# A change to a kernel

A Trainium2 kernel in raw Bass. Each change is traced through the code before it is run; then its result is given, and at the end why.

## The reference

~~~python
import numpy as np
import jax
import jax.numpy as jnp
def _softmax(x, axis=-1):
    return jax.nn.softmax(x, axis=axis)
def _gelu(x):
    return jax.nn.gelu(x, approximate=True)
def _silu(x):
    return jax.nn.silu(x)
def _sigmoid(x):
    return jax.nn.sigmoid(x)
def _layernorm(x, axis=-1, eps=1e-05):
    m = jnp.mean(x, axis=axis, keepdims=True)
    v = jnp.var(x, axis=axis, keepdims=True)
    return (x - m) / jnp.sqrt(v + eps)
def _scatter_add(tgt, idx, src, axis=0):
    return tgt.at[idx].add(src)
def _segment_sum(src, seg, n):
    return jax.ops.segment_sum(src, seg, n)
kernel_name = 'mk_recurrent_d1_jaxref_r8_319757'
def setup_inputs(seed: int=0):
    np.random.seed(seed)
    _w = jnp.asarray
    def _L0_attn_setup():
        import jax, jax.numpy as jnp
        import numpy as np
        D_MODEL = 128
        N_SCALES = 2
        R_MIN, R_MAX = (0.9, 0.999)
        TH_MIN, TH_MAX = (0.01, 1.0)
        B, S, D_IN = (4, 512, 128)
        D_PER = D_MODEL // N_SCALES
        def _scan_op(q_i, q_j):
            a_i, b_i = q_i
            a_j, b_j = q_j
            return (a_i * a_j, a_j * b_i + b_j)
        key = jax.random.key(seed)
        ks = jax.random.split(key, 16)
        scale = 1.0 / np.sqrt(D_IN)
        inp = {'x': jax.random.normal(ks[0], (B, S, D_IN), jnp.float32)}
        k = 1
        for i in range(N_SCALES):
            inp[f'W_re{i}'] = jax.random.normal(ks[k], (D_IN, D_PER), jnp.float32) * scale
            k += 1
            inp[f'b_re{i}'] = jnp.zeros((D_PER,), jnp.float32)
            inp[f'W_im{i}'] = jax.random.normal(ks[k], (D_IN, D_PER), jnp.float32) * scale
            k += 1
            inp[f'b_im{i}'] = jnp.zeros((D_PER,), jnp.float32)
        inp['W_gate'] = jax.random.normal(ks[k], (D_MODEL, D_MODEL), jnp.float32) * (1.0 / np.sqrt(D_MODEL))
        inp['b_gate'] = jnp.zeros((D_MODEL,), jnp.float32)
        return inp
    _L0_attn_in = _L0_attn_setup()
    def _L0_ffn_setup():
        import jax, jax.numpy as jnp
        import numpy as np
        B, T, D = (1, 128, 128)
        E, S, H = (8, 2, 512)
        key = jax.random.key(seed)
        kx, kg, k1, k2, k3 = jax.random.split(key, 5)
        X = jax.random.normal(kx, (B, T, D), jnp.float32)
        Wg = jax.random.normal(kg, (D, E), jnp.float32) * 0.02
        bg = jnp.zeros((E,), jnp.float32)
        W1 = jax.random.normal(k1, (E, D, H), jnp.float32) * 0.02
        W3 = jax.random.normal(k3, (E, D, H), jnp.float32) * 0.02
        W2 = jax.random.normal(k2, (E, H, D), jnp.float32) * 0.02
        return {'X': X, 'Wg': Wg, 'bg': bg, 'W1': W1, 'W2': W2, 'W3': W3}
    _L0_ffn_in = _L0_ffn_setup()
    _d = {'L0_attn_x': _L0_attn_in['x'], 'L0_attn_W_re0': _L0_attn_in['W_re0'], 'L0_attn_b_re0': _L0_attn_in['b_re0'], 'L0_attn_W_im0': _L0_attn_in['W_im0'], 'L0_attn_b_im0': _L0_attn_in['b_im0'], 'L0_attn_W_re1': _L0_attn_in['W_re1'], 'L0_attn_b_re1': _L0_attn_in['b_re1'], 'L0_attn_W_im1': _L0_attn_in['W_im1'], 'L0_attn_b_im1': _L0_attn_in['b_im1'], 'L0_attn_W_gate': _L0_attn_in['W_gate'], 'L0_attn_b_gate': _L0_attn_in['b_gate'], 'L0_ffn_Wg': _L0_ffn_in['Wg'], 'L0_ffn_bg': _L0_ffn_in['bg'], 'L0_ffn_W1': _L0_ffn_in['W1'], 'L0_ffn_W2': _L0_ffn_in['W2'], 'L0_ffn_W3': _L0_ffn_in['W3']}
    _x0 = _d['L0_attn_x']
    _d['L0_attn_x'] = jax.random.normal(jax.random.fold_in(jax.random.key(seed), 1), (16, 256, 128), dtype=_x0.dtype)
    del _x0
    return _d
def reference(L0_attn_x, L0_attn_W_re0, L0_attn_b_re0, L0_attn_W_im0, L0_attn_b_im0, L0_attn_W_re1, L0_attn_b_re1, L0_attn_W_im1, L0_attn_b_im1, L0_attn_W_gate, L0_attn_b_gate, L0_ffn_Wg, L0_ffn_bg, L0_ffn_W1, L0_ffn_W2, L0_ffn_W3):
    def _L0_attn_ref(x, W_re0, b_re0, W_im0, b_im0, W_re1, b_re1, W_im1, b_im1, W_gate, b_gate):
        import jax, jax.numpy as jnp
        import numpy as np
        D_MODEL = 128
        N_SCALES = 2
        R_MIN, R_MAX = (0.9, 0.999)
        TH_MIN, TH_MAX = (0.01, 1.0)
        B, S, D_IN = (4, 512, 128)
        D_PER = D_MODEL // N_SCALES
        def _scan_op(q_i, q_j):
            a_i, b_i = q_i
            a_j, b_j = q_j
            return (a_i * a_j, a_j * b_i + b_j)
        r_vals = np.linspace(R_MAX, R_MIN, N_SCALES)
        th_vals = np.linspace(TH_MIN, TH_MAX, N_SCALES)
        Ws = [(W_re0, b_re0, W_im0, b_im0), (W_re1, b_re1, W_im1, b_im1)]
        h_scales = []
        for i in range(N_SCALES):
            r = float(r_vals[i])
            theta = float(th_vals[i])
            a_c = np.complex64(r * np.exp(1j * theta))
            W_re, b_re, W_im, b_im = Ws[i]
            b = (x @ W_re + b_re + 1j * (x @ W_im + b_im)).astype(jnp.complex64) * (1.0 - r)
            a = jnp.full(b.shape, a_c, dtype=jnp.complex64)
            _, h = jax.lax.associative_scan(_scan_op, (a, b), axis=1)
            h_scales.append(h.real)
        h = jnp.concatenate(h_scales, axis=-1)
        gate = jax.nn.sigmoid(h @ W_gate + b_gate)
        return gate * h
    def _L0_ffn_ref(X, Wg, bg, W1, W2, W3):
        import jax, jax.numpy as jnp
        import numpy as np
        B, T, D = (1, 128, 128)
        E, S, H = (8, 2, 512)
        logits = jnp.einsum('btd,de->bte', X, Wg) + bg
        topv, topi = jax.lax.top_k(logits, S)
        w = jax.nn.softmax(topv, axis=-1)
        xs = X[:, :, None, :] * w[..., None]
        out = X
        for e in range(E):
            h = jax.nn.silu(jnp.einsum('btsd,dh->btsh', xs, W1[e])) * jnp.einsum('btsd,dh->btsh', xs, W3[e])
            y = jnp.einsum('btsh,hd->btsd', h, W2[e])
            mask = (topi == e)[..., None]
            out = out + jnp.where(mask, y, 0.0).sum(axis=2)
        return out
    x = L0_attn_x
    xn = _layernorm(x, axis=-1)
    s = _L0_attn_ref(xn, L0_attn_W_re0, L0_attn_b_re0, L0_attn_W_im0, L0_attn_b_im0, L0_attn_W_re1, L0_attn_b_re1, L0_attn_W_im1, L0_attn_b_im1, L0_attn_W_gate, L0_attn_b_gate)
    g = _silu(_L0_ffn_ref(xn, L0_ffn_Wg, L0_ffn_bg, L0_ffn_W1, L0_ffn_W2, L0_ffn_W3))
    x = x + s * g
    return x
_drawn_inputs = setup_inputs
def setup_inputs(seed=0):
    import zlib
    import numpy as np
    out = dict(_drawn_inputs(seed))
    spreads = {'L0_attn_b_re0': (0.0, 0.8),
     'L0_attn_b_im0': (0.0, 0.8),
     'L0_attn_b_re1': (0.0, 0.8),
     'L0_attn_b_im1': (0.0, 0.8),
     'L0_attn_b_gate': (0.0, 0.8),
     'L0_ffn_bg': (0.0, 0.8)}
    factors = {'L0_attn_W_re0': 8.0,
     'L0_attn_W_im0': 8.0,
     'L0_attn_W_gate': 8.0,
     'L0_ffn_Wg': 8.0,
     'L0_ffn_W1': 8.0,
     'L0_ffn_W2': 8.0,
     'L0_ffn_W3': 8.0}
    for name, (base, spread) in spreads.items():
        noise = np.random.default_rng([zlib.crc32(name.encode()), seed]).standard_normal(out[name].shape)
        drawn = base * np.exp(spread * noise) if base else spread * noise
        out[name] = jnp.asarray(drawn.astype(out[name].dtype))
    for name, factor in factors.items():
        out[name] = (out[name] * factor).astype(out[name].dtype)
    return out
~~~

## The kernel

This version passes the check below. Parts that the changes do not touch are left out, as marked.

~~~python
from contextlib import ExitStack
import numpy as np
import concourse.bass as bass
import concourse.mybir as mybir
F32 = mybir.dt.float32
F32R = mybir.dt.float32r
BF16 = mybir.dt.bfloat16
I32 = mybir.dt.int32
U32 = mybir.dt.uint32
ALU = mybir.AluOpType
ACT = mybir.ActivationFunctionType
X = mybir.AxisListType.X
P = 128
B, S, D = 16, 256, 128
TOK = B * S
NT = TOK // P
E, K, HID = 8, 2, 512
NC = HID // P
SC = 2
DP = D // SC
UW = 2 * SC * DP
GT = 8
NG = NT // GT
GB = GT // 2
HT4 = GT // 2
ROWS = K * GT
# ... lines 27 to 32 left out
EC = 3 * NC
EW = EC * P
# ... lines 35 to 43 left out
YB = 4
# ... lines 45 to 53 left out
        for part, f in enumerate((powers.real, -powers.imag)):
# ... lines 55 to 72 left out
PLAN_AT = {1: 2, 2: 15, 3: 31}
REST_AT = {0: 0, 1: 6, 2: 20}
ROWS_EACH = 2
HALF = ROWS // 2
# ... lines 77 to 84 stand in the diff
    return STEPS.get(j, ())
def build(nc, x, w_re0, b_re0, w_im0, b_im0, w_re1, b_re1, w_im1, b_im1, w_gate, b_gate,
          w_g, b_g, w1, w2, w3, mix, mix_sums, out):
    rows_dram = nc.dram_tensor("rows_dram", (IDLE + P, ROW), F32).ap()
    y_dram = nc.dram_tensor("y_dram", (K * TOK, D), F32).ap()
    xn_dram = nc.dram_tensor("xn_dram", (TOK, D), F32).ap()
# ... lines 91 to 96 left out
    with ctx:
        def sb(name, shape, dt):
            return ctx.enter_context(nc.sbuf_tensor(name, shape, dt))
        def sem(name):
            return ctx.enter_context(nc.semaphore(name))
        ew = sb("ew", [P, E * EC, 2, P], F32R)
        pair = ew[:].rearrange("p c s d -> p (c s d)")[:, 0:K * NT * D].bitcast(F32).rearrange(
            "p (s n d) -> p s n d", s=K, d=D)
        stage = sb("stage", [P, 2 * EW], F32)
        silu = stage[:, 0:2 * HID].rearrange("p (k w) -> p k w", k=2)
        hid = stage[:, 2 * HID:4 * HID].rearrange("p (k w) -> p k w", k=2)
# ... lines 108 to 126 stand in the diff
        region = sb("region", [P, E], F32)
        keep_sum = sb("keep_sum", [P, E, GT + 1], F32)
        half_power = sb("half_power", [P, GT], F32)
        pad_row = sb("pad_row", [P, ROW], F32)
        PW = UW + E
        proj_hi, proj_lo = sb("proj_hi", [P, UW], F32R), sb("proj_lo", [P, UW], F32R)
        route_hi_lo = sb("route_hi_lo", [P, 2 * E], F32R)
# ... lines 134 to 142 stand in the diff
        gate_raw, tables = tables[:, 0:D], tables[:, D:]
        sums, tables = tables[0:2, 0:SC * S], tables[:, SC * S:]
        pbias, gbias_raw = tables[0:2, 0:D], tables[:, D:D + 1]
        stats = sb("stats", [P, GT, 6], F32)
# ... lines 147 to 149 left out
        rows = sb("rows", [P, ROWS, ROW], F32)
        slot_row = sb("slot_row", [P, 2, ROWS], U32)
# ... lines 152 to 163 left out
        count, avail, tile_end, jump, used, taken, hop = (
            sb(n, [1, E], F32) for n in ("count", "avail", "tile_end", "jump", "used", "taken", "hop"))
# ... lines 166 to 172 left out
        banks = [ctx.enter_context(nc.psum_tensor(f"bank{i}", [P, 512], F32)) for i in range(8)]
        a_bank, c_bank, hidt_bank = banks[0:3]
        y_bank, rt_bank = banks[3][:, 0:2 * D], banks[4][:, 0:P]
        xt_bank = [(banks[6], banks[0]), (banks[6], banks[7]), (banks[7], banks[7]), (banks[7], banks[7])]
        route_bank = [banks[4]] + [banks[7]] * (NG - 1)
# ... lines 178 to 180 left out
        h_bank = ht_bank = gate_bank = banks[5:7]
        u_bank = [banks[0:4]] + [(banks[5], banks[6], banks[5], banks[6])] * (NG - 1)
        PAIRS = (2, 3, 0, 1)
        consts_in, proj_in, mix_in = sem("consts_in"), sem("proj_in"), sem("mix_in")
# ... lines 185 to 195 stand in the diff
        xn_done = [sem(f"xn_done{k}") for k in range(2)]
        xt_ready, xt_hi_done, xt_lo_done = sem("xt_ready"), sem("xt_hi_done"), sem("xt_lo_done")
        logits_ready, route = sem("logits_ready"), sem("route")
        gap_done, turn_w_done, weight_done = sem("gap_done"), sem("turn_w_done"), sem("weight_done")
        prefix_done, pos_ready, idx_done = sem("prefix_done"), sem("pos_ready"), sem("idx_done")
        carry_done, count_ready, count_seen = sem("carry_done"), sem("count_ready"), sem("count_seen")
        ids_done, row_done = sem("ids_done"), sem("row_done")
        sent = [[sem(f"sent{q}_{half}") for half in range(2)] for q in range(NG)]
        planning, planned, pad_out = sem("planning"), sem("planned"), sem("pad_out")
        u_ready, u_hi_done, u_lo_done = sem("u_ready"), sem("u_hi_done"), sem("u_lo_done")
        h_ready, h_done = sem("h_ready"), sem("h_done")
        ht_ready, ht_hi_done, ht_lo_done = sem("ht_ready"), sem("ht_hi_done"), sem("ht_lo_done")
        gate_ready, tanh_done = sem("gate_ready"), sem("tanh_done")
        tanh_ready, gated_done = sem("tanh_ready"), sem("gated_done")
        row_in = [sem(f"row_in{k}") for k in range(TURN)]
        y_out = [sem(f"y_out{k}") for k in range(TURN)]
        rt_ready, rt_hi_done, rt_lo_done = sem("rt_ready"), sem("rt_hi_done"), sem("rt_lo_done")
        a_ready, silu_done = sem("a_ready"), sem("silu_done")
        c_ready, hid_done = sem("c_ready"), sem("hid_done")
        hidt_ready, hidt_hi_done, hidt_lo_done = sem("hidt_ready"), sem("hidt_hi_done"), sem("hidt_lo_done")
        y_ready, y_done = sem("y_ready"), sem("y_done")
        tail_in, stored = sem("tail_in"), sem("stored")
        pair_in = [sem(f"pair_in{c}") for c in range(CHUNKS)]
        pair_sum_done, sum_ready, silu2_done = sem("pair_sum_done"), sem("sum_ready"), sem("silu2_done")
        prod_done, res_done = sem("prod_done"), sem("res_done")
# ... lines 221 to 240 left out
        def _(sp):
            def normed(q):
                for half in range(2):
                    sp.wait_ge(xn_done[half], HT4 * (q + 1))
# ... lines 245 to 257 stand in the diff
                             w2[e].rearrange("(c p) d -> p c d", p=P)).then_inc(w_in[k], 16)
            def store_normed(q):
                normed(q)
                sp.dma_start(xn_tiles[:, q * GT:(q + 1) * GT, :], xn[q % 2]).then_inc(xn_out[q % 2], 16)
            sp.dma_start(x_in_sb[:, 0:HT4], x_tiles[:, 0:HT4, :]).then_inc(x_first, 16)
            tokens(0)
            sp.dma_start(g_bias[:], b_g.partition_broadcast(P)).then_inc(consts_in, 16)
            tokens(1)
            weights(0)
            sp.dma_start(sums, mix_sums).then_inc(consts_in, 16)
            for n, b in enumerate(b_proj):
                sp.dma_start(pbias[n % 2:n % 2 + 1, (n // 2) * DP:(n // 2 + 1) * DP],
# ... lines 270 to 283 stand in the diff
                    sp.wait_ge(made, 5)
                    sp.dma_start(rows_dram[IDLE:IDLE + P, :], pad_row[:]).then_inc(pad_out, 16)
                    sp.wait_ge(planned, 2 * NG + 1)
                    for start in loaded(mybir.EngineType.SP, 2 * J, E, IDLE - P):
                        sp.dma_start(rows_dram[bass.ds(start, P), :], pad_row[:]).then_inc(pad_out, 16)
                    sp.wait_ge(pad_out, 16 * (E + 1))
                sp.wait_ge(planned, 2 * (g + 1))
                for half in range(2):
                    sp.wait_ge(sent[g][half], 16 * HALF)
            def load_tail(part):
                n = slice(part * PART, (part + 1) * PART)
                if part == 0:
                    for k in range(2):
                        sp.wait_ge(xn_out[k], 16 * (NG // 2))
                    sp.wait_ge(row_done, ROWS * NG)
                    sp.wait_ge(gated_done, 2 * NG)
                    sp.wait_ge(gate_ready, 2 * NG)
                sp.dma_start(x_all[:, n, :], x_tiles[:, n, :]).then_inc(tail_in, 16)
                sp.dma_start(xn_all[:, n, :], xn_tiles[:, n, :]).then_inc(tail_in, 16)
            starts = []
            for j in range(J):
# ... lines 305 to 315 left out
                if j >= TURN:
                    sp.wait_ge(y_out[k], j // TURN * 16)
                sp.dma_start(row[:, k], rows_dram[bass.ds(starts[j], P), :]).then_inc(row_in[k], 16)
# ... lines 319 to 321 left out
            for c in range(CHUNKS):
                sp.wait_ge(res_done, c + 1)
# ... lines 324 to 327 left out
        def _(pool):
# ... lines 329 to 377 left out
            pool.iota(pad_row[:, D:ROW].bitcast(U32), [[0, 1]], base=DUMP, channel_multiplier=1).then_inc(made, 1)
# ... lines 379 to 408 left out
        def _(act):
            for n, w in enumerate(w_proj):
                act.dma_start(proj_raw[:, n * DP:(n + 1) * DP], w).then_inc(proj_in, 16)
            act.dma_start(proj_raw[:, UW:PW], w_g).then_inc(proj_in, 16)
            act.preload_act_table(ACT.Silu)
            act.dma_start(mix_raw, mix).then_inc(mix_in, 16)
            act.wait_ge(proj_in, 16 * 5)
# ... lines 416 to 423 stand in the diff
                    act.wait_ge(lay_ready, 3 * LAID.index(e) + m + 1)
                    at = e * EC + m * NC
                    act.activation(ew[:, at:at + NC, 1], banks[m][:].rearrange("p (c d) -> p c d", c=NC),
                                   ACT.Copy).then_inc(w_laid, 1)
            def normed(q, half):
                act.wait_ge(nmr_done, q + 1)
                if q > 1 and half == 0:
                    act.wait_ge(xn_out[q % 2], q // 2 * 16)
                for i in range(half * HT4, (half + 1) * HT4):
                    act.activation(xn[q % 2][:, i], x_of[q][:, i], ACT.Identity, bias=nmr[:, i:i + 1],
                                   scale=rstd[:, i:i + 1]).then_inc(xn_done[half], 1)
            def tokens_hi(q, half):
                act.wait_ge(xt_ready, q * 2 + half + 1)
                act.activation(xt_hi[:, half], xt_bank[q][half][:], ACT.Copy).then_inc(xt_hi_done, 1)
            def projection_hi(q, first):
                for n in range(first, first + 2):
                    act.wait_ge(u_ready, q * NC + n + 1)
# ... lines 441 to 453 stand in the diff
                    act.activation(ht_hi[:, half], ht_bank[half][:], ACT.Copy).then_inc(ht_hi_done, 1)
            def gate_tanh(q):
                for half in range(2):
# ... lines 457 to 465 left out
            def weighted_rows(q, first, end):
                if first == 0:
                    act.wait_ge(weight_done, q * 2 + 2)
                for n in range(first, end):
                    if q and n % HALF == 0:
                        act.wait_ge(sent[q - 1][n // HALF], 16 * HALF)
                    i, slot = n // K, n % K
                    act.activation(rows[:, n, 0:D], xn[q % 2][:, i], ACT.Copy,
                                   scale=weight[:, slot, i:i + 1]).then_inc(row_done, 1)
            def other_tables_hi():
# ... lines 476 to 523 stand in the diff
                    gate_tanh(q)
            def row_hi(j):
                act.wait_ge(rt_ready, j + 1)
                act.activation(rt_hi[:, j % 2], rt_bank, ACT.Copy).then_inc(rt_hi_done, 1)
            row_hi(0)
            row_hi(1)
            for j in range(J + 1):
# ... lines 531 to 537 left out
                if j >= 1:
                    act.wait_ge(hidt_ready, j)
                    act.activation(hidt_hi[:, (j - 1) % 2], hidt_bank[:], ACT.Copy).then_inc(hidt_hi_done, 1)
# ... lines 541 to 556 left out
            for c in range(CHUNKS):
# ... lines 558 to 560 left out
                act.activation(silu2[:, c % 2], banks[c][:], ACT.Silu).then_inc(silu2_done, 1)
        @block.vector
        def _(dve):
            def statistics(q, first, end):
                for i in range(first, end):
                    if i == (0 if q else HT4):
                        dve.wait_ge(x_in[q % 2], q // 2 * 16 + 16)
                    dve.bn_stats(stats[:, i], x_of[q][:, i]).then_inc(stats_done, 1)
# ... lines 569 to 572 left out
            def variance(q):
                dve.wait_ge(moments_done, q * GT + GT)
                dve.tensor_scalar(var_eps[:], moments[:, q % 2, :, 1], EPS, None, ALU.add).then_inc(var_done, 1)
            def shift_of_mean(q):
                dve.wait_ge(rstd_done, q + 1)
                if q:
                    dve.wait_ge(xn_done[1], HT4 * q)
                    if q > 1:
                        dve.wait_ge(xn_done[0], HT4 * q)
# ... lines 582 to 591 stand in the diff
                                  ALU.subtract).then_inc(xt_lo_done, 1)
            def projection_lo(q, first):
                for n in range(first, first + 2):
                    dve.wait_ge(u_hi_done, q * NC + n + 1)
# ... lines 596 to 601 stand in the diff
                    dve.tensor_tensor(ht_lo[:, half], ht_bank[half][:], ht_hi[:, half].bitcast(F32),
                                      ALU.subtract).then_inc(ht_lo_done, 1)
            def gated_out(q):
                for half in range(2):
                    dve.wait_ge(tanh_ready, q * 2 + half + 1)
                    dve.scalar_tensor_tensor(
# ... lines 608 to 610 left out
                        op0=ALU.add, op1=ALU.mult).then_inc(gated_done, 1)
# ... lines 612 to 615 left out
            def routing(q, n):
# ... lines 617 to 629 left out
                elif n in (3, 9):
                    if s:
                        if q:
                            dve.wait_ge(turn_w_done, q)
                        dve.tensor_tensor(gap[:], best[:, 1], best[:, 0], ALU.subtract).then_inc(gap_done, 1)
# ... lines 635 to 685 left out
            def planning_step(g, n):
# ... lines 687 to 718 left out
                elif n == 11:
                    dve.tensor_scalar(plan[:, at:at + tiles], plan_g[:, 0:tiles], base[:], float(IDLE),
                                      ALU.add, ALU.min).then_inc(planned, 1)
                elif n == 12:
                    dve.tensor_scalar(plan[:, J + at:J + at + tiles], plan_f[:, 1, 0:tiles], float(E - 1),
                                      float(2 * EW), ALU.min, ALU.mult).then_inc(planned, 1)
                elif last:
                    dve.tensor_tensor(plan[:, 2 * J:], count[:], region[0:1, :], ALU.add).then_inc(planned, 1)
            def plan_rest(g, n):
# ... lines 728 to 734 left out
                elif n == 2:
                    then(dve.tensor_tensor(used[:, 1:E], used[:, 1:E], taken[:, 0:E - 1], ALU.subtract))
                elif n == 3:
                    then(dve.tensor_scalar(base[:], used[:, 0:1], float(P), None, ALU.mult))
                elif n == 4:
                    then(dve.tensor_tensor(hop[:, 0:E - 1], used[:, 1:E], used[:, 0:E - 1], ALU.subtract))
                elif n == 5:
                    then(dve.tensor_scalar(hop[:, 0:E - 1], hop[:, 0:E - 1], float(P), float(REG),
                                           ALU.mult, ALU.add))
            dve.wait_ge(x_first, 16)
# ... lines 745 to 751 stand in the diff
                                  ALU.subtract, ALU.mult).then_inc(xn_done[0], 1)
# ... lines 753 to 800 stand in the diff
                    gated_out(q)
            def small_step(j, s):
                for q, at in ROUTE_AT.items():
                    n = (j - at) * 4 + s
# ... lines 805 to 822 left out
            for j in range(J + 2):
# ... lines 824 to 838 left out
                if 1 <= j <= J:
                    dve.wait_ge(hidt_hi_done, j)
                    dve.tensor_tensor(hidt_lo[:, (j - 1) % 2], hidt_bank[:], hidt_hi[:, (j - 1) % 2].bitcast(F32),
                                      ALU.subtract).then_inc(hidt_lo_done, 1)
# ... lines 843 to 869 left out
        def _(pe):
# ... lines 871 to 885 left out
            def group_logits(q):
# ... lines 887 to 889 left out
                for i in range(GT):
                    half, at = i // HT4, (i % HT4) * P
                    to = logits_at[q][:, 2 * i * E:2 * (i + 1) * E]
                    pe.matmul(to, xt_hi[:, half, at:at + P], route_hi_lo[:], start=True, stop=False,
                              skip_group_check=True)
# ... lines 895 to 897 left out
            def places(q):
                pe.wait_ge(prefix_done, q + 1)
                to = pos_at[q].rearrange("p (e i) -> p e i", e=E)
# ... lines 901 to 907 left out
            def projection(q, first):
                if q == 0:
                    pe.wait_ge(split_lo, 2)
                for n in range(first, first + 2):
                    p = PAIRS[n]
                    if q and n < 2:
                        pe.wait_ge(gated_done, 2 * (q - 1) + n + 1)
                    elif q:
                        pe.wait_ge(u_lo_done, NC * q + n - 1)
                    for i in (2 * p, 2 * p + 1):
                        half, at = i // HT4, (i % HT4) * P
                        mm = product(u_bank[q][n][:, (i % 2) * UW:(i % 2 + 1) * UW],
                                     (xt_hi[:, half, at:at + P], xt_lo[:, half, at:at + P]),
                                     (proj_hi[:], proj_lo[:]))
                    mm.then_inc(u_ready, 1)
            def bias_of_h():
                pe.wait_ge(consts_in, 16 * N_CONSTS)
                for tb in range(2):
                    for i in range(SC):
                        mm = pe.matmul(h_bank[0][:, tb * D + i * DP:tb * D + (i + 1) * DP],
                                       sums[:, i * S + tb * P:i * S + (tb + 1) * P],
                                       pbias[:, i * DP:(i + 1) * DP], start=True, stop=True)
# ... lines 930 to 945 stand in the diff
                    terms = [(src, blk, part) for src, blk in halves for part in range(2)]
                    for n, (src, blk, part) in enumerate(terms):
                        at = ((i * 2 + part) * 2 + blk) * P
                        col = (i * 2 + part) * DP
# ... lines 950 to 956 stand in the diff
                for half in range(2):
                    for i in range(HT4):
                        t = pe.transpose(ht_bank[half][:, i * P:(i + 1) * P], h[:, half * HT4 + i], ident[:])
                    t.then_inc(ht_ready, 1)
# ... lines 961 to 974 left out
            def step(name, q, *part):
# ... lines 976 to 983 left out
                elif name == "project":
                    projection(q, *part)
                elif name == "mix":
                    mixing(q, *part)
                elif name == "turn":
                    h_t(q)
                elif name == "gate":
                    gate(q)
                elif name == "back":
# ... lines 993 to 1006 stand in the diff
                              start=False, stop=True, skip_group_check=True).then_inc(lay_ready, 1)
            pe.wait_ge(made, 1)
            for n in range(WARM):
# ... lines 1010 to 1022 stand in the diff
            mixing(0, 0)
            mixing(0, 1)
            places(1)
            low_parts(5)
            count_rows(1)
            low_parts(7)
            def transpose_row(j):
# ... lines 1030 to 1034 left out
                pe.transpose(rt_bank, row[:, j % TURN, 0:D], ident[:]).then_inc(rt_ready, 1)
# ... lines 1036 to 1039 left out
            def up(j, col):
                for c, bank, ready, seen in ((0, a_bank, a_ready, silu_done), (NC, c_bank, c_ready, hid_done)):
# ... lines 1042 to 1044 left out
                    to = bank[:].rearrange("p (c d) -> p c d", c=NC)
                    pe.matmul(to, rt_hi[:, j % 2], hi, start=True, stop=False)
                    pe.matmul(to, rt_lo[:, j % 2], hi, start=False, stop=False)
                    pe.matmul(to, rt_hi[:, j % 2], lo, start=False, stop=True).then_inc(ready, 1)
# ... lines 1049 to 1055 left out
            def down(j, col):
# ... lines 1057 to 1059 left out
                for c in range(NC):
# ... lines 1061 to 1063 left out
                    mm = pe.matmul(y_bank[:, 0:D], lo, w[:, 0:D], start=False, stop=(c == NC - 1),
                                   skip_group_check=True)
# ... lines 1066 to 1121 left out
~~~

## The check

Each version is built for the chip and then run in the instruction-level simulator with its race detector on. The run must end, and the outputs must be finite and agree with the reference within bounds. A version can fail by a data race, a semaphore race, a deadlock, NaN or inf, wrong values, a read of memory that it has not written, or a refusal by the build. The simulator fills memory that was never written with NaN and refuses most reads of bytes that still belong to an earlier tile. The race detector takes semaphore waits and drains, with what follows from them, as order. Queue order serves between TensorE's matmuls and transposes, except in the row-tile case below; on another engine it does not order a compute instruction's write after an earlier compute instruction's read, whatever the distance. It also counts as data races, when nothing orders them, two engines on one PSUM bank and 32-partition quadrant, reads included; two matmuls from different row tiles of one tiling mode into one bank and quadrant; and two Pool instructions in which different Q7 cores both read or both write the same 16 partitions, the cores being counted from each operand's start partition. A wait on an engine's compute instruction covers its earlier compute instructions. Most reads of SBUF or PSUM bytes last written under another tensor's name are refused, padding included.

## Change 1, to the kernel above

~~~diff
--- before.py
+++ after.py
@@ -77,8 +77,9 @@
 ROUTE_STEPS, PLAN_STEPS, REST_STEPS = 20, 14, 6
 CHOSEN = 17
 Y_EARLY = 3
-WARM = 48
-LAID = (5, 7)
+WARM = 52
+SPLIT, LAID = (0, 1, 2, 4, 3, 6), (5, 7)
+PLACE = (0, 1, 2, 3, 0, 1, 2, 0)
 X_LOAD_AT, XN_STORE_AT = {3: 11}, {2: 11, 3: 26}
 TAIL_AT = {52: 0, 56: 1, 60: 2, 64: 3}
 def steps_after(j):
@@ -108,19 +109,19 @@
         y = stage[:, 4 * HID:6 * HID].rearrange("p (k d) -> p k d", d=D)
         pair_sum = stage[:, 0:4 * HID].rearrange("p (k w) -> p k w", w=HID)
         silu2 = stage[:, 4 * HID:6 * HID].rearrange("p (k w) -> p k w", w=HID)
-        YB, WB = 2 * HID // D, 3
+        YB, WB = 2 * HID // D, 4
         gated = sb("gated", [P, NT, D], F32)
         early = sb("early", [P, NT, D], F32)
-        x_in_sb, h, x_all = early[:, 0:GT], early[:, 3 * GT:4 * GT], early[:]
-        x_of = [x_in_sb, early[:, 2 * GT:3 * GT], x_in_sb, x_in_sb]
-        xn = [early[:, GT * (k + 1):GT * (k + 2)] for k in range(2)]
+        x_in_sb, h, x_all = early[:, 2 * GT:3 * GT], early[:, 3 * GT:4 * GT], early[:]
+        xn = [early[:, GT * k:GT * (k + 1)] for k in range(2)]
+        x_of = [x_in_sb, xn[1], x_in_sb, x_in_sb]
         u = sb("u", [P, 2, GT, UW], F32R)
         u_hi, u_lo = u[:, 0], u[:, 1]
         ht_hi, ht_lo = (u[:, s, 0:HT4].rearrange("p (h i) d -> p h (i d)", h=2) for s in range(2))
         xn_all = u[:].rearrange("p s i d -> p (s i d)").bitcast(F32).rearrange("p (n d) -> p n d", d=D)
         tanh_t = gated[:].rearrange("p (n i) d -> p n (i d)", i=HT4)
         ident = sb("ident", [P, P], F32)
-        ident_r, minus_r = sb("ident_r", [P, P], F32R), sb("minus_r", [P, P], F32R)
+        minus_r = sb("minus_r", [P, P], F32R)
         ones_bf = sb("ones_bf", [P, P], BF16)
         before = sb("before", [P, P], BF16)
         first_key = sb("first_key", [P, E], F32)
@@ -134,9 +135,10 @@
         gate_hi, gate_lo = sb("gate_hi", [P, D], F32R), sb("gate_lo", [P, D], F32R)
         gbias, g_bias = sb("gbias", [P, 1], F32), sb("g_bias", [P, E], F32)
         mix_hi, mix_lo = sb("mix_hi", [P, SC * 4 * P], F32R), sb("mix_lo", [P, SC * 4 * P], F32R)
-        h_bias_hi, h_bias_lo = sb("h_bias_hi", [P, 2, D], F32R), sb("h_bias_lo", [P, 2, D], F32R)
+        h_bias = sb("h_bias", [P, 2, D], F32)
         tables = gated[:].rearrange("p i d -> p (i d)")
-        ew_raw = [stage[:, 0:EW], stage[:, EW:2 * EW], tables[:, NT * D - EW:]]
+        ew_raw = [stage[:, 0:EW], stage[:, EW:2 * EW], tables[:, NT * D - EW:],
+                  early[:, 2 * GT:4 * GT].rearrange("p i d -> p (i d)")[:, 0:EW]]
         ones, tables = tables[:, 0:P], tables[:, P:]
         mix_raw, tables = tables[:, 0:SC * 4 * P], tables[:, SC * 4 * P:]
         proj_raw, tables = tables[:, 0:PW], tables[:, PW:]
@@ -185,11 +187,11 @@
         filled, made = sem("filled"), sem("made")
         split_hi, split_lo = sem("split_hi"), sem("split_lo")
         mix_hi_done, mix_lo_done = sem("mix_hi_done"), sem("mix_lo_done")
-        hb_ready, hb_hi_done, hb_lo_done = sem("hb_ready"), sem("hb_hi_done"), sem("hb_lo_done")
+        hb_ready, hb_done = sem("hb_ready"), sem("hb_done")
         x_first, x_in = sem("x_first"), [sem(f"x_in{k}") for k in range(2)]
         w_in = [sem(f"w_in{k}") for k in range(WB)]
         w_hi_done, w_lo_done = sem("w_hi_done"), sem("w_lo_done")
-        lay_ready, w_laid = sem("lay_ready"), sem("w_laid")
+        w_hi_laid, lay_ready, w_laid = sem("w_hi_laid"), sem("lay_ready"), sem("w_laid")
         xn_out = [sem(f"xn_out{k}") for k in range(2)]
         stats_done, moments_done, var_done = sem("stats_done"), sem("moments_done"), sem("var_done")
         rstd_done, nmr_done = sem("rstd_done"), sem("nmr_done")
@@ -245,13 +247,16 @@
             def tokens(q):
                 if q > 1:
                     normed(q - 1 if q > 2 else 0)
+                    sp.wait_ge(w_lo_done, SPLIT.index(3) + 1)
                 first = 0 if q else HT4
                 sp.dma_start(x_of[q][:, first:], x_tiles[:, q * GT + first:(q + 1) * GT, :]
                              ).then_inc(x_in[q % 2], 16)
             def weights(e):
-                k = e % WB
+                k = PLACE[e]
+                if k == 3:
+                    normed(0)
                 if e >= WB:
-                    sp.wait_ge(w_lo_done, e - WB + 1)
+                    sp.wait_ge(w_lo_done, SPLIT.index(max(d for d in range(e) if PLACE[d] == k)) + 1)
                 for m, w in enumerate((w1, w3)):
                     sp.dma_start(ew_raw[k][:, m * HID:(m + 1) * HID], w[e]).then_inc(w_in[k], 16)
                 sp.dma_start(ew_raw[k][:, 2 * HID:EW].rearrange("p (c d) -> p c d", c=NC),
@@ -270,14 +275,14 @@
                              b.unsqueeze(0)).then_inc(consts_in, 16)
             sp.dma_start(gate_raw, w_gate).then_inc(consts_in, 16)
             sp.dma_start(gbias_raw, b_gate.unsqueeze(1)).then_inc(consts_in, 16)
-            weights(1)
-            weights(2)
+            for e in range(1, 4):
+                weights(e)
             store_normed(0)
+            weights(4)
+            store_normed(1)
+            for e in range(5, E):
+                weights(e)
             tokens(2)
-            weights(3)
-            store_normed(1)
-            for e in range(4, E):
-                weights(e)
             def rows_sent(g):
                 if g == NG - 1:
                     sp.wait_ge(filled, 1)
@@ -416,8 +421,8 @@
             act.activation(route_hi_lo[:, 0:E], proj_raw[:, UW:PW], ACT.Copy).then_inc(split_hi, 1)
             act.activation(proj_hi[:], proj_raw[:, 0:UW], ACT.Copy).then_inc(split_hi, 1)
             def weights_hi(e):
-                act.wait_ge(w_in[e % WB], (e // WB + 1) * 48)
-                act.activation(ew[:, e * EC:(e + 1) * EC, 0], ew_raw[e % WB].rearrange("p (c d) -> p c d", c=EC),
+                act.wait_ge(w_in[PLACE[e]], 48 * (PLACE[:e].count(PLACE[e]) + 1))
+                act.activation(ew[:, e * EC:(e + 1) * EC, 0], ew_raw[PLACE[e]].rearrange("p (c d) -> p c d", c=EC),
                                ACT.Copy).then_inc(w_hi_done, 1)
             def weights_laid(e):
                 for m in range(3):
@@ -441,13 +446,6 @@
                     p = PAIRS[n]
                     act.activation(u_hi[:, 2 * p:2 * p + 2], u_bank[q][n][:].rearrange("p (i d) -> p i d", i=2),
                                    ACT.Copy).then_inc(u_hi_done, 1)
-            def h_out(q, tb):
-                act.wait_ge(h_ready, q * 2 + tb + 1)
-                if q and tb == 0:
-                    act.wait_ge(gated_done, q * 2)
-                act.activation(h.rearrange("p (b t) d -> p t b d", t=2)[:, tb],
-                               h_bank[tb][:].rearrange("p (b d) -> p b d", b=GB), ACT.Copy
-                               ).then_inc(h_done, 1)
             def h_hi(q):
                 for half in range(2):
                     act.wait_ge(ht_ready, q * 2 + half + 1)
@@ -476,48 +474,41 @@
                 act.wait_ge(consts_in, 16 * N_CONSTS)
                 act.activation(gate_hi[:], gate_raw, ACT.Copy).then_inc(split_hi, 1)
                 act.wait_ge(made, 1)
-                act.activation(ident_r[:], ident[:], ACT.Copy).then_inc(split_hi, 1)
                 act.activation(minus_r[:], ident[:], ACT.Copy, scale=-1.0).then_inc(split_hi, 1)
                 act.wait_ge(mix_in, 16)
                 act.activation(mix_hi[:], mix_raw, ACT.Copy).then_inc(mix_hi_done, 1)
                 act.wait_ge(hb_ready, 1)
-                act.activation(h_bias_hi[:].rearrange("p t d -> p (t d)"), h_bank[0][:, 0:2 * D], ACT.Copy
-                               ).then_inc(hb_hi_done, 1)
+                act.activation(h_bias[:].rearrange("p t d -> p (t d)"), h_bank[0][:, 0:2 * D], ACT.Copy
+                               ).then_inc(hb_done, 1)
             normed(0, 1)
             tokens_hi(0, 0)
             tokens_hi(0, 1)
             weights_hi(0)
-            normed(1, 0)
-            normed(1, 1)
             other_tables_hi()
             weights_hi(1)
+            normed(1, 0)
             turning_weight(0)
             weighted_rows(0, 0, 4)
+            normed(1, 1)
+            weighted_rows(0, 4, 8)
             projection_hi(0, 0)
             tokens_hi(1, 0)
             tokens_hi(1, 1)
-            weighted_rows(0, 4, 8)
             weights_hi(2)
+            weighted_rows(0, 8, ROWS)
+            weights_hi(4)
             projection_hi(0, 2)
-            weighted_rows(0, 8, ROWS)
             weights_hi(3)
-            weights_hi(4)
             turning_weight(1)
-            weights_hi(5)
-            h_out(0, 0)
-            h_out(0, 1)
+            weights_hi(6)
+            weighted_rows(1, 0, HALF)
             weights_laid(5)
-            weights_hi(6)
-            weights_hi(7)
             weights_laid(7)
-            weighted_rows(1, 0, HALF)
             def after_step(name, q, *part):
                 if name == "tokens":
                     tokens_hi(q, *part)
                 elif name == "project":
                     projection_hi(q, *part)
-                elif name == "mix":
-                    h_out(q, *part)
                 elif name == "turn":
                     h_hi(q)
                 elif name == "gate":
@@ -582,10 +573,14 @@
                 dve.scalar_tensor_tensor(out=nmr[:], in0=moments[:, q % 2, :, 0], scalar=-1.0, in1=rstd[:],
                                          op0=ALU.mult, op1=ALU.mult).then_inc(nmr_done, 1)
             def weights_lo(e):
-                dve.wait_ge(w_hi_done, e + 1)
-                dve.tensor_tensor(ew[:, e * EC:(e + 1) * EC, 1], ew_raw[e % WB].rearrange("p (c d) -> p c d", c=EC),
+                dve.wait_ge(w_hi_done, SPLIT.index(e) + 1)
+                dve.tensor_tensor(ew[:, e * EC:(e + 1) * EC, 1], ew_raw[PLACE[e]].rearrange("p (c d) -> p c d", c=EC),
                                   ew[:, e * EC:(e + 1) * EC, 0].bitcast(F32), ALU.subtract
                                   ).then_inc(w_lo_done, 1)
+            def weights_hi(e):
+                dve.wait_ge(w_in[PLACE[e]], 48 * (PLACE[:e].count(PLACE[e]) + 1))
+                dve.tensor_copy(ew[:, e * EC:(e + 1) * EC, 0], ew_raw[PLACE[e]].rearrange("p (c d) -> p c d", c=EC)
+                                ).then_inc(w_hi_laid, 1)
             def tokens_lo(q, half):
                 dve.wait_ge(xt_hi_done, q * 2 + half + 1)
                 dve.tensor_tensor(xt_lo[:, half], xt_bank[q][half][:], xt_hi[:, half].bitcast(F32),
@@ -596,6 +591,18 @@
                     p = PAIRS[n]
                     dve.tensor_tensor(u_lo[:, 2 * p:2 * p + 2], u_bank[q][n][:].rearrange("p (i d) -> p i d", i=2),
                                       u_hi[:, 2 * p:2 * p + 2].bitcast(F32), ALU.subtract).then_inc(u_lo_done, 1)
+            def h_out(q, tb):
+                if q == 0 and tb == 0:
+                    dve.wait_ge(hb_done, 1)
+                dve.wait_ge(h_ready, q * 2 + tb + 1)
+                if q and tb == 0:
+                    dve.wait_ge(gated_done, q * 2)
+                    dve.wait_ge(ht_ready, q * 2)
+                if q == 0:
+                    dve.wait_ge(w_lo_done, SPLIT.index(3) + 1)
+                dve.tensor_tensor(h.rearrange("p (b t) d -> p t b d", t=2)[:, tb],
+                                  h_bank[tb][:].rearrange("p (b d) -> p b d", b=GB),
+                                  h_bias[:, tb].unsqueeze(1).broadcast_to([P, GB, D]), ALU.add).then_inc(h_done, 1)
             def h_lo(q):
                 for half in range(2):
                     dve.wait_ge(ht_hi_done, q * 2 + half + 1)
@@ -745,7 +752,6 @@
             statistics(0, 0, GT)
             means(0)
             variance(0)
-            statistics(1, 0, 5)
             shift_of_mean(0)
             for i in range(HT4):
                 dve.tensor_scalar(xn[0][:, i], x_in_sb[:, i], moments[:, 0, i, 0:1], rstd[:, i:i + 1],
@@ -753,48 +759,52 @@
             dve.wait_ge(split_hi, 2)
             dve.tensor_tensor(route_hi_lo[:, E:2 * E], proj_raw[:, UW:PW],
                               route_hi_lo[:, 0:E].bitcast(F32), ALU.subtract).then_inc(split_lo, 1)
+            statistics(1, 0, 4)
+            tokens_lo(0, 0)
+            tokens_lo(0, 1)
             dve.tensor_tensor(proj_lo[:], proj_raw[:, 0:UW], proj_hi[:].bitcast(F32), ALU.subtract
                               ).then_inc(split_lo, 1)
-            statistics(1, 5, GT)
+            statistics(1, 4, GT)
             means(1)
             variance(1)
-            tokens_lo(0, 0)
-            tokens_lo(0, 1)
-            shift_of_mean(1)
-            weights_lo(0)
             dve.wait_ge(made, 9)
             for n in range(ROUTE_STEPS):
                 routing(0, n)
+                if n == 8:
+                    shift_of_mean(1)
+            weights_lo(0)
             weights_lo(1)
             projection_lo(0, 0)
             tokens_lo(1, 0)
             tokens_lo(1, 1)
             weights_lo(2)
-            projection_lo(0, 2)
             dve.wait_ge(consts_in, 16 * N_CONSTS)
             dve.tensor_scalar(gbias[:], gbias_raw, 0.5, None, ALU.mult).then_inc(split_lo, 1)
             dve.wait_ge(split_hi, 3)
             dve.tensor_tensor(gate_lo[:], gate_raw, gate_hi[:].bitcast(F32), ALU.subtract).then_inc(split_lo, 1)
             dve.wait_ge(mix_hi_done, 1)
             dve.tensor_tensor(mix_lo[:], mix_raw, mix_hi[:].bitcast(F32), ALU.subtract).then_inc(mix_lo_done, 1)
-            dve.wait_ge(hb_hi_done, 1)
-            dve.tensor_tensor(h_bias_lo[:].rearrange("p t d -> p (t d)"), h_bank[0][:, 0:2 * D],
-                              h_bias_hi[:].rearrange("p t d -> p (t d)").bitcast(F32), ALU.subtract
-                              ).then_inc(hb_lo_done, 1)
-            weights_lo(3)
+            weights_lo(4)
+            projection_lo(0, 2)
             for n in range(CHOSEN):
                 routing(1, n)
-            weights_lo(4)
+            weights_lo(3)
+            weights_hi(5)
             for n in range(CHOSEN, ROUTE_STEPS):
                 routing(1, n)
+            h_out(0, 0)
+            h_out(0, 1)
             for n in range(PLAN_STEPS):
                 planning_step(0, n)
+            weights_hi(7)
             weights_lo(6)
             def after_step(name, q, *part):
                 if name == "tokens":
                     tokens_lo(q, *part)
                 elif name == "project":
                     projection_lo(q, *part)
+                elif name == "mix":
+                    h_out(q, *part)
                 elif name == "turn":
                     h_lo(q)
                 elif name == "back":
@@ -930,16 +940,11 @@
                 mm.then_inc(hb_ready, 1)
             def mixing(q, tb):
                 if q == 0 and tb == 0:
-                    pe.wait_ge(split_hi, 4)
                     pe.wait_ge(mix_lo_done, 1)
-                    pe.wait_ge(hb_lo_done, 1)
+                    pe.wait_ge(hb_done, 1)
                 if q == 0 and tb == 1:
                     pe.wait_ge(xt_lo_done, 4)
                 pe.wait_ge(u_lo_done, (q + 1) * NC)
-                to = h_bank[tb][:].rearrange("p (b d) -> p b d", b=GB)
-                for n, b in enumerate((h_bias_hi, h_bias_lo)):
-                    pe.matmul(to, ident_r[:], b[:, tb].unsqueeze(1).broadcast_to([P, GB, D]),
-                              start=(n == 0), stop=False, skip_group_check=True)
                 halves = [(0, 1), (1, 0)] if tb else [(0, 0)]
                 for i in range(SC):
                     to = h_bank[tb][:].rearrange("p (b s c) -> p b s c", b=GB, s=SC)[:, :, i]
@@ -950,7 +955,7 @@
                         v = [t.rearrange("p (b t) c -> p t b c", t=2)[:, src, :, col:col + DP]
                              for t in (u_hi, u_lo)]
                         mm = product(to, (mix_hi[:, at:at + P], mix_lo[:, at:at + P]), v,
-                                     False, n == len(terms) - 1)
+                                     n == 0, n == len(terms) - 1)
                 mm.then_inc(h_ready, 1)
             def h_t(q):
                 pe.wait_ge(h_done, q * 2 + 2)
@@ -993,14 +998,14 @@
                     tanh_back(q)
             def low_parts(e):
                 n = LAID.index(e)
-                pe.wait_ge(w_hi_done, e + 1)
+                pe.wait_ge(w_hi_laid, n + 1)
                 if n == 0:
                     pe.wait_ge(u_lo_done, NC)
-                    pe.wait_ge(split_hi, 5)
+                    pe.wait_ge(split_hi, 4)
                 else:
                     pe.wait_ge(w_laid, 3 * n)
                 for m in range(3):
-                    pe.matmul(banks[m][:], ident[:], ew_raw[e % WB][:, m * HID:(m + 1) * HID], start=True, stop=False,
+                    pe.matmul(banks[m][:], ident[:], ew_raw[PLACE[e]][:, m * HID:(m + 1) * HID], start=True, stop=False,
                               skip_group_check=True)
                     at = e * EC + m * NC
                     pe.matmul(banks[m][:].rearrange("p (c d) -> p c d", c=NC), minus_r[:], ew[:, at:at + NC, 0],
@@ -1010,13 +1015,13 @@
                 pe.transpose(banks[3][:, 0:P], ident[:], ident[:])
             tokens_t(0, 0)
             tokens_t(0, 1)
+            bias_of_h()
             group_logits(0)
-            bias_of_h()
             projection(0, 0)
-            projection(0, 2)
             pe.wait_ge(made, 9)
             places(0)
             count_rows(0)
+            projection(0, 2)
             tokens_t(1, 0)
             tokens_t(1, 1)
             group_logits(1)
~~~

### Trace

1. The hunks, in order.
 - Constants: WARM becomes 52, with new SPLIT=(0,1,2,4,3,6) and PLACE=(0,1,2,3,0,1,2,0).
 - Buffers: WB is 4. In `early`, xn[0] is rows 0–7, xn[1] 8–15, x_in_sb 16–23, h 24–31. `ident_r` goes, one F32 `h_bias` replaces the split pair, and `ew_raw[3]` lies in `early`.
 - Semaphores: hb_done replaces two, `w_hi_laid` is new, and w_in has four members.
 - SP: waits in `tokens` and `weights`, and the load order.
 - ACT: `weights_hi` indices, h_out removed, ident_r removed, order changed.
 - DVE: `weights_lo` indices, new `weights_hi` and `h_out`, order changed.
 - PE: mixing loses its bias matmuls and sets start on n==0; low_parts takes new waits; the opening order changes.

2. Does each slot reload wait for its last reader? `sp.wait_ge(w_lo_done, SPLIT.index(max(...)) + 1)` gives e=4 (slot 0, after 0): 1; e=5 (after 1): 2; e=6 (after 2): 3; e=7 (after 4): index 3, so 4. DVE calls weights_lo in the order 0,1,2,4,3,6, and ACT calls weights_hi in that same order. Thus `dve.wait_ge(w_hi_done, SPLIT.index(e) + 1)` names the right increment, and each low pass covers ACT's read of the slot.

3. Load counts: `48 * (PLACE[:e].count(PLACE[e]) + 1)` gives 48 for 0–3, 96 for 4, 5 and 6, and 144 for 7. Three DMAs share a semaphore, but each wait is for the full sum, and a slot's next batch is issued only after the previous one was consumed. No partial count can meet a wait.

4. Slot 3 is 1536 columns of `early[:, 16:32]`, rows 16–27, so it overlaps x_in_sb and half of h. Does the load overwrite live tokens? For k==3, SP runs normed(0): both xn_done at 4. DVE's statistics(0) precede its xn_done, and ACT's increments follow its x reads, so x_in_sb is dead. The reload by tokens(2) waits `w_lo_done` at 5, the increment of weights_lo(3). h_out(0,0) waits for that same 5 before writing h. Overlap closed both ways.

5. xn[1] and x_of[1] are one range, rows 8–15. ACT normalises it in place after nmr_done 2, which DVE issues after statistics(1). Old x_of[1] and xn[1] were likewise the same rows 16–23, and input and output coincide exactly.

6. Could moving shift_of_mean(1) into routing(0) make a cycle? ACT's normed(1,0) needs nmr_done 2, raised after n==8. ACT's turning_weight(0) follows, fed by a gap from n=9. Neither blocks steps 0–8: those need logits from PE, which needs tokens_lo(0,*) and split_lo 1, both earlier on DVE. shift_of_mean(1) itself needs xn_done[1] at 4, from ACT's much earlier normed(0,1). No cycle.

7. PE opening: bias_of_h waits only on consts_in, which SP issues before weights(1), so ACT's hb_ready wait ends. projection(0,0) needs split_lo 2, raised before routing. places(0) needs routing(0), which now has only weights_lo after it. ACT's projection_hi(0,0) follows rows that need weight_done 2, also from routing(0). projection(0,2) has no wait and uses banks 2 and 3, while places uses bank 4.

8. xt_hi reuse: tokens_hi(1,0) waits xt_ready 3, set by tokens_t(1,0) after projection(0,2) on PE, so every read of the first tokens is over. For the tokens' WAR on xn[0], normed(2) follows nmr_done 3. DVE before that has passed projection_lo(0,2), waiting on u_hi_done 4, which ACT issues after weighted_rows(0,8,ROWS). That read is ordered even though normed(1,1) now precedes part of the rows.

9. Middle stretch: ACT runs hi(2), rows, hi(4), projection_hi(0,2), hi(3), turning_weight(1), hi(6), rows(1), laid(5), laid(7). DVE runs lo(4), projection_lo(0,2), routing(1) to 16, lo(3), hi(5), the rest, h_out, planning, hi(7), lo(6). lo(3) needs hi(3), which stands before turning_weight(1). hi(5) needs SP's load at w_lo 2. PE does both mixings and places(1) before low_parts(5), so the rest of routing(1) is fed. low_parts(7) needs w_laid 3, after rows(1), whose weight_done 4 comes from routing(1). No loop shows; the internals of routing and of Pool are left out.

10. low_parts: w_hi_laid is 1 for expert 5 and 2 for 7, in DVE's order. split_hi now totals route, proj, gate, minus = 4, matching `pe.wait_ge(split_hi, 4)`. Slots 0 and 1 of `stage` hold 7 and 5 when PE reads them; the later writers of silu and hid follow a_ready and c_ready on PE. Slot 2 ends with expert 6, in gated rows 20–31. DVE's lo(6) precedes every later step on DVE, and PE and ACT reach those rows only through h_done of later groups. The copy writes F32R from F32 on VectorE, between SBUF operands.

11. Does dropping the bias matmuls leave stale PSUM sums? Bank 5 held the bias. With `n == 0` as start, i=0's first product overwrites its columns and later ones add. i=1's start clears the bits of the whole bank, as the Trainium skill's PSUM page describes, but leaves data; group i=0 is already complete. The values survive. mixing(0,0) waits hb_done, so ACT's read of bank 5 is finished.

12. h_out on DVE: one PSUM operand, one SBUF broadcast, shapes [128,4,128]. h_bias is written by ACT under that name, with hb_done awaited. It reads bank 5 while PE fills bank 6; h_t writes either only after h_done 2. For q≥1 it waits gated_done 2q and ht_ready 2q. Is gated_done, now a self-wait, reachable? PE's projection(q) also waits on gated_done of q−1, so `back` of q−1 must precede project(q) and mix(q) in the shared step order. DVE's gated_out comes first.

13. Tail: `load_tail` covers x_in_sb and h through row_done, gated_done and gate_ready. Dropped hb and ident_r names have no printed remaining use. The w_lo_done total stays 6; w_hi_done falls from 8 to 6, with no printed wait above 6. SBUF shrinks.

14. The riskiest access is expert 3's load over x_in_sb and h; normed(0) and the two `w_lo_done` waits at 5 close it. No printed line gives a failure, so the forecast is a pass, with residual doubt in the unseen routing and step lists.

Verdict before the run: it passes the check (chance of passing: 82 in 100).

### Result

The version passed the check. It also gave the right result on a Trainium2 chip.

## Why change 1 passed

A near version gave wrong values:

~~~text
output 0 (16, 256, 128): relative error 1.419e-01 (under 2e-2 is asked for); farthest at (0, 175, 64): 6.003885269165039 for -4.043625831604004
~~~

From that version to this one (the hunks that bear on the fault; 14 others are left out):

~~~diff
--- before.py
+++ after.py
@@ -1029,8 +1022,8 @@
             places(0)
             count_rows(0)
+            projection(0, 2)
             tokens_t(1, 0)
             tokens_t(1, 1)
             group_logits(1)
-            projection(0, 2)
             mixing(0, 0)
             mixing(0, 1)
~~~

The easiest place to break is the moved `projection(0, 2)`. It multiplies group 0's tokens from `xt_hi` and `xt_lo`, which hold one group only. This version moves it behind `count_rows(0)` but keeps it ahead of `tokens_t(1, 0)` on PE. ACT's `tokens_hi(1, 0)` waits for `xt_ready` 3, and DVE's `tokens_lo` waits for `xt_hi_done` 3. Matmuls complete in program order, by the Trainium skill's TensorE page, so the old tokens are read before either write.

The near version calls `projection(0, 2)` after `tokens_t(1, 0)`, `tokens_t(1, 1)` and `group_logits(1)`. `PAIRS` gives p = 0 and 1 there, so tiles 0 to 3 of group 0, which are batches 0 and 1, are multiplied from group 1's `xt_hi[:, 0]`. The message's farthest point, (0, 175, 64), lies in batch 0. No race was reported, likely because `group_logits(1)` already waits for group 1's tokens; its waits are left out. The other lines that differ move the bias from matmuls to an add and h_out from ACT to DVE. They are not printed here and are not needed to explain a wrong batch 0, though they were not run apart.

The deciding rule is in the code: a single token buffer must have its last use before the next group's turn refills it.

The trace in hindsight. The forecast was right. Step 8 decided it: "every read of the first tokens is over" holds because `projection(0, 2)` stands before `tokens_t(1, 0)`.

Step 7 is false twice. "projection(0,2) has no wait": with q = 0 it runs `pe.wait_ge(split_lo, 2)`, already met. "only weights_lo after it": `weights_lo(0)` and `weights_lo(1)` are followed by `projection_lo(0, 0)` and more.

Steps 6, 7, 8 and 9 rested partly on left-out lines: the waits of `group_logits`, the body of `tokens_t`, `pos_at` and the routing steps. Step 12 relied on the unseen shared step order. The pass settles those doubts for the simulator, and the reported correct chip result agrees.

To carry over. When a call that reads a single reused buffer is moved along its engine's queue, check that it still precedes the instruction whose increment lets another engine refill that buffer; if it falls behind, the run can be fully ordered and still read the next group's data.
